# Gated cross-attention layer followed by a top-2 mixture-of-experts feed-forward network

A Trainium2 kernel in raw Bass, and a series of changes to it. Each change is traced through the code, then its result is given.

The kernel treats the batch in G groups of T = 4, and in each group runs NE = 9 feed-forward steps: the shared expert at k = 0 and eight routed experts. At each step the PE computes gate and up products from fp16 high and low halves, ACT and the DVE form the hidden values, ACT and Pool split them again into `hid_hi` and `hid_lo` in NBUF = 3 slots, and down writes one of two y_ps banks that add_y adds into x_all. The attention, normalisation and routing of group g + 1 are interleaved with the steps of group g. Every compute engine has its own program with a prologue, a loop over G - 1 groups and a last body. Semaphores that only count upward order the engines, and y_in_ps and y_added also count one startup use of y_ps[0] for the transposed weights.

## The inputs

The reference program's inputs, by name, type and shape:

~~~text
x: float32 [32, 128, 128]
ctx_1024: float32 [32, 77, 128]
g_xattn: float32 [1]
g_ffn: float32 [1]
L0_xattn_W: float32 [128, 256]
L0_xattn_b: float32 [128]
L0_xattn_gamma: float32 [128]
L0_xattn_beta: float32 [128]
L0_ffn_gate_w: float32 [128, 8]
L0_ffn_w_gate: float32 [8, 128, 256]
L0_ffn_w_up: float32 [8, 128, 256]
L0_ffn_w_down: float32 [8, 256, 128]
L0_ffn_ws_gate: float32 [128, 256]
L0_ffn_ws_up: float32 [128, 256]
L0_ffn_ws_down: float32 [256, 128]
~~~

## The kernel

This version passes the check below.

~~~python
from contextlib import ExitStack
import concourse.bass as bass
from concourse import mybir
ALU = mybir.AluOpType
ACT = mybir.ActivationFunctionType
AX = mybir.AxisListType
F32 = mybir.dt.float32
F16 = mybir.dt.float16
P = 128
LN_EPS = 1e-5
TOPK_EPS = 1e-20
ACT_SCALE = 64.0
W_SCALE = 64.0
HID_SCALE = 4.0
def flamingo_gated_layer(nc, x, ctx_kv, g_xattn, g_ffn, W, b, gamma, beta,
                         gate_w, w_gate, w_up, w_down, ws_gate, ws_up, ws_down, out):
    B, S, H = x.shape
    V = ctx_kv.shape[1]
    E, _, D = w_gate.shape
    assert S == P and H == P and D == 2 * P
    T = 4
    G = B // T
    TH = T * H
    TV = T * V
    NE = E + 1
    C = D // P
    UNITS = C * NE
    NBUF = 3
    with ExitStack() as stack:
        def sb(name, shape, dt=F32):
            return stack.enter_context(nc.sbuf_tensor(name, shape, dt))
        def ps(name, shape):
            return stack.enter_context(nc.psum_tensor(name, shape, F32))
        def sem(name):
            return stack.enter_context(nc.semaphore(name))
        ident = sb("ident", [P, P])
        w_rows = sb("w_rows", [P, 2 * H])
        w_ctx_T = sb("w_ctx_T", [P, H])
        w_qry_T = sb("w_qry_T", [P, H])
        gain = sb("gain", [P, TH])
        shift = sb("shift", [P, TH])
        g_raw = sb("g_raw", [P, 2])
        g_tanh = sb("g_tanh", [P, 2])
        ffn_gain = sb("ffn_gain", [P, 1])
        first_code = sb("first_code", [P, T, E])
        w_f32 = sb("w_f32", [P, NE, 3, D])
        w_hi = sb("w_hi", [P, NE, 3, D], F16)
        w_lo = sb("w_lo", [P, NE, 3, D], F16)
        gw_f32 = sb("gw_f32", [P, E])
        gw_hi = sb("gw_hi", [P, E], F16)
        gw_lo = sb("gw_lo", [P, E], F16)
        x_all = sb("x_all", [P, B * H])
        hT_hi = sb("hT_hi", [P, B * S], F16)
        hT_lo = sb("hT_lo", [P, B * S], F16)
        ctx_in = sb("ctx_in", [V, T, H])
        stats = sb("stats", [P, T, 6])
        mean2 = sb("mean2", [P, T])
        mean = sb("mean", [P, T])
        half_diff = sb("half_diff", [P, T])
        sq_sum = sb("sq_sum", [P, T])
        var_eps = sb("var_eps", [P, T])
        rstd = sb("rstd", [P, T])
        minus_half = sb("minus_half", [P, T])
        xn = sb("xn", [P, TH])
        qT = sb("qT", [P, TH])
        cT = sb("cT", [P, TV])
        neg_max = sb("neg_max", [P, T])
        attn = sb("attn", [P, T, V])
        attn_sum = sb("attn_sum", [P, T])
        attn_rec = sb("attn_rec", [P, T])
        attnT = sb("attnT", [V + 1, TH])
        ctxW = sb("ctxW", [V + 1, TH])
        pn = sb("pn", [P, TH])
        pg = sb("pg", [P, TH])
        xs = sb("xs", [P, TH])
        x1 = sb("x1", [P, TH])
        hn = sb("hn", [P, TH])
        logit = sb("logit", [P, T, E])
        top = sb("top", [P, T])
        code = sb("code", [P, T, E])
        best = sb("best", [P, T])
        one1 = sb("one1", [P, T, E])
        logit2 = sb("logit2", [P, T, E])
        one2 = sb("one2", [P, T, E])
        picked = sb("picked", [P, T, E])
        below_top = sb("below_top", [P, T, E])
        expo = sb("expo", [P, T, E])
        chosen = sb("chosen", [P, T, E])
        sum_all = sb("sum_all", [P, T])
        sum_two = sb("sum_two", [P, T])
        weight = sb("weight", [P, T, E])
        silu = sb("silu", [P, C, TH])
        hid = sb("hid", [P, C, TH])
        hid_hi = sb("hid_hi", [P, NBUF, C, TH], F16)
        hid_lo = sb("hid_lo", [P, NBUF, C, TH], F16)
        gate_ps = [ps(f"gate_ps{c}", [P, TH]) for c in range(C)]
        up_ps = [ps(f"up_ps{c}", [P, TH]) for c in range(C)]
        y_ps = [ps(f"y_ps{i}", [P, TH]) for i in range(2)]
        bank_a = ps("bank_a", [P, 512])
        bank_b = ps("bank_b", [P, 512])
        x_in = sem("x_in")
        x_rest_in = sem("x_rest_in")
        ctx_landed = sem("ctx_landed")
        small_in = sem("small_in")
        w_chunks = [(0, 1), (1, 3), (3, 6), (6, 9)]
        w_in = [sem(f"w_in{i}") for i in range(len(w_chunks))]
        ident_ready = sem("ident_ready")
        consts_ready = sem("consts_ready")
        tanh_ready = sem("tanh_ready")
        gain_ready = sem("gain_ready")
        w_hi_ready = sem("w_hi_ready")
        w_lo_ready = sem("w_lo_ready")
        dve_step = sem("dve_step")
        pool_step = sem("pool_step")
        var_ready = sem("var_ready")
        rstd_ready = sem("rstd_ready")
        xn_ready = sem("xn_ready")
        xT_in_ps = sem("xT_in_ps")
        ctxT_in_ps = sem("ctxT_in_ps")
        qT_ready = sem("qT_ready")
        cT_ready = sem("cT_ready")
        score_in_ps = sem("score_in_ps")
        ctxW_in_ps = sem("ctxW_in_ps")
        max_ready = sem("max_ready")
        ctxW_ready = sem("ctxW_ready")
        exp_ready = sem("exp_ready")
        attn_ready = sem("attn_ready")
        attnT_in_ps = sem("attnT_in_ps")
        attnT_ready = sem("attnT_ready")
        proj_in_ps = sem("proj_in_ps")
        pn_ready = sem("pn_ready")
        x1_ready = sem("x1_ready")
        hn_ready = sem("hn_ready")
        hT_in_ps = sem("hT_in_ps")
        hT_hi_ready = sem("hT_hi_ready")
        hT_lo_ready = sem("hT_lo_ready")
        logit_in_ps = sem("logit_in_ps")
        logit_read = sem("logit_read")
        below_ready = sem("below_ready")
        expo_ready = sem("expo_ready")
        gate_in_ps = sem("gate_in_ps")
        up_in_ps = sem("up_in_ps")
        silu_ready = sem("silu_ready")
        hid_ready = sem("hid_ready")
        hid_hi_ready = sem("hid_hi_ready")
        hid_lo_ready = sem("hid_lo_ready")
        y_in_ps = sem("y_in_ps")
        y_added = sem("y_added")
        stored = sem("stored")
        x_d = x.rearrange("b p h -> p b h")
        out_d = out.rearrange("b p h -> p b h")
        ctx_d = ctx_kv.rearrange("b v h -> v b h")
        x_v = x_all[:, :].rearrange("p (b h) -> p b h", h=H)
        block = stack.enter_context(nc.Block())
        def tile_cols(t, n=H):
            return slice(t * n, (t + 1) * n)
        def parts(t, e):
            return w_hi[:, e, t, :], w_lo[:, e, t, :]
        @block.sync
        def _(sp):
            sp.dma_start(x_v[:, 0:T, :], x_d[:, 0:T, :]).then_inc(x_in, 16)
            sp.dma_start(ctx_in[:, :, :], ctx_d[:, 0:T, :]).then_inc(ctx_landed, 16)
            sp.dma_start(w_rows[:, :], W).then_inc(small_in, 16)
            sp.dma_start(g_raw[:, 0:1], g_xattn.partition_broadcast(P)).then_inc(small_in, 16)
            sp.dma_start(g_raw[:, 1:2], g_ffn.partition_broadcast(P)).then_inc(small_in, 16)
            sp.dma_start(gw_f32[:, :], gate_w).then_inc(small_in, 16)
            for t in range(T):
                sp.dma_start(gain[:, tile_cols(t)], gamma.partition_broadcast(P)).then_inc(small_in, 16)
                sp.dma_start(shift[:, tile_cols(t)], beta.partition_broadcast(P)).then_inc(small_in, 16)
                sp.dma_start(ctxW[V:V + 1, tile_cols(t)], b.unsqueeze(0)).then_inc(small_in, 16)
            sp.dma_start(x_v[:, T:B, :], x_d[:, T:B, :]).then_inc(x_rest_in, 16)
            def load_ctx(a):
                sp.wait_ge(ctxT_in_ps, a)
                sp.dma_start(ctx_in[:, :, :], ctx_d[:, bass.ts(a, T), :]).then_inc(ctx_landed, 16)
            def store(g):
                sp.wait_ge(y_added, 1 + NE * (g + 1))
                sp.dma_start(out_d[:, bass.ts(g, T), :], x_v[:, bass.ts(g, T), :]).then_inc(stored, 16)
            load_ctx(1)
            with sp.Fori(0, G - 2) as g:
                load_ctx(g + 2)
                store(g)
            store(G - 2)
            store(G - 1)
            sp.wait_ge(stored, 16 * G)
        @block.gpsimd
        def _(pool):
            pool.memset(ident[:, :], 0.0).then_inc(pool_step, 1)
            for e in range(E):
                last = pool.memset(first_code[:, :, e:e + 1], float(E - e))
            last.then_inc(consts_ready, 1)
            pool.memset(minus_half[:, :], -0.5).then_inc(consts_ready, 1)
            pool.memset(attnT[:, :], 1.0).then_inc(consts_ready, 1)
            pool.wait_ge(consts_ready, 3)
            pool.wait_ge(pool_step, 1)
            pool.affine_select(out=ident[:, :], in_=ident[:, :], compare_op=ALU.not_equal, fill=1.0,
                               base=0, pattern=[[-1, P]], channel_multiplier=1).then_inc(ident_ready, 1)
            def rstd_pow(a, n):
                pool.wait_ge(var_ready, 3 * a + n + 1)
                pool.tensor_tensor(rstd[:, :], var_eps[:, :], minus_half[:, :], ALU.pow).then_inc(rstd_ready, 1)
            def residual(a):
                k = 1 + 2 * a
                if isinstance(a, int) and a == 0:
                    pool.wait_ge(gain_ready, 2)
                    pool.wait_ge(x_in, 16)
                pool.tensor_tensor(xs[:, :], x_all[:, bass.ts(a, TH)], shift[:, :], ALU.add).then_inc(pool_step, 1)
                pool.wait_ge(pn_ready, a + 1)
                pool.tensor_tensor(pg[:, :], pn[:, :], gain[:, :], ALU.mult).then_inc(pool_step, 1)
                pool.wait_ge(pool_step, k + 2)
                if not (isinstance(a, int) and a == 0):
                    pool.wait_ge(y_added, 1 + NE * (a - 1) + 1)
                pool.tensor_tensor(x1[:, :], xs[:, :], pg[:, :], ALU.add).then_inc(x1_ready, 1)
            def hid_low(g, k, c):
                s = NE * g + k
                u = C * s + c
                pool.wait_ge(hid_hi_ready, u + 1)
                pool.tensor_tensor(hid_lo[:, k % NBUF, c, :], hid[:, c, :], hid_hi[:, k % NBUF, c, :],
                                   ALU.subtract).then_inc(hid_lo_ready, 1)
            rstd_pow(0, 0)
            rstd_pow(0, 1)
            residual(0)
            rstd_pow(0, 2)
            hid_low(0, 0, 0)
            def body(g, last=False):
                for k in range(1, NE if last else NE + 1):
                    hid_low(g, k - 1, 1)
                    if not last:
                        if k == 1:
                            rstd_pow(g + 1, 0)
                        if k == 5:
                            rstd_pow(g + 1, 1)
                        if k == 6:
                            residual(g + 1)
                        if k == 7:
                            rstd_pow(g + 1, 2)
                    hid_low(g, k, 0)
                if last:
                    hid_low(g, NE - 1, 1)
            pool.wait_ge(x_rest_in, 16)
            with pool.Fori(0, G - 1) as g:
                body(g)
            body(G - 1, last=True)
        @block.scalar
        def _(act):
            for n, (lo, hi) in enumerate(w_chunks):
                if lo == 0:
                    act.dma_start(w_f32[:, 0, 0, :], ws_gate).then_inc(w_in[n], 16)
                    act.dma_start(w_f32[:, 0, 1, :], ws_up).then_inc(w_in[n], 16)
                    act.dma_start(w_f32[:, 0, 2, :],
                                  ws_down.rearrange("(p c) h -> p (c h)", c=C)).then_inc(w_in[n], 16)
                else:
                    act.dma_start(w_f32[:, lo:hi, 0, :],
                                  w_gate[lo - 1:hi - 1].rearrange("e h d -> h e d")).then_inc(w_in[n], 16)
                    act.dma_start(w_f32[:, lo:hi, 1, :],
                                  w_up[lo - 1:hi - 1].rearrange("e h d -> h e d")).then_inc(w_in[n], 16)
                    act.dma_start(w_f32[:, lo:hi, 2, :],
                                  w_down[lo - 1:hi - 1].rearrange("e (p c) h -> p e (c h)", c=C)).then_inc(w_in[n], 16)
            act.wait_ge(small_in, 16 * (4 + 3 * T))
            act.activation(g_tanh[:, :], g_raw[:, :], ACT.Tanh).then_inc(tanh_ready, 1)
            def evac_T(a):
                act.wait_ge(xT_in_ps, a + 1)
                if not (isinstance(a, int) and a == 0):
                    act.wait_ge(proj_in_ps, a)
                act.copy(qT[:, :], bank_a[:, :]).then_inc(qT_ready, 1)
                act.wait_ge(ctxT_in_ps, a + 1)
                act.copy(cT[:, :], bank_b[:, 0:TV]).then_inc(cT_ready, 1)
            def softmax_exp(a):
                act.wait_ge(max_ready, a + 1)
                for t in range(T):
                    ins = act.activation(attn[:, t, :], bank_a[:, tile_cols(t, V)], ACT.Exp,
                                         bias=neg_max[:, t:t + 1], accum_out=attn_sum[:, t:t + 1])
                ins.then_inc(exp_ready, 1)
            def evac_attnT(a):
                act.wait_ge(attnT_in_ps, a + 1)
                if isinstance(a, int) and a == 0:
                    act.wait_ge(consts_ready, 3)
                act.copy(attnT[0:V, :], bank_a[0:V, :]).then_inc(attnT_ready, 1)
            def hT_high(a):
                act.wait_ge(hT_in_ps, a + 1)
                act.copy(hT_hi[:, bass.ts(a, TH)], bank_a[:, :]).then_inc(hT_hi_ready, 1)
            def route_exp(a):
                act.wait_ge(below_ready, a + 1)
                act.activation(expo[:, :, :], below_top[:, :, :], ACT.Exp).then_inc(expo_ready, 1)
            def silu_unit(g, k, c):
                s = NE * g + k
                u = C * s + c
                act.wait_ge(gate_in_ps, u + 1)
                if not isinstance(u, int):
                    act.wait_ge(hid_ready, u - 1)
                act.activation(silu[:, c, :], gate_ps[c][:, :], ACT.Silu,
                               scale=1.0 / (ACT_SCALE * W_SCALE)).then_inc(silu_ready, 1)
            def hid_high(g, k, c):
                s = NE * g + k
                u = C * s + c
                act.wait_ge(hid_ready, u + 1)
                if not isinstance(s, int) or s >= NBUF:
                    act.wait_ge(y_in_ps, 1 + NE * g + max(k - NBUF + 1, 0))
                act.copy(hid_hi[:, k % NBUF, c, :], hid[:, c, :]).then_inc(hid_hi_ready, 1)
            evac_T(0)
            act.wait_ge(w_in[0], 48)
            act.mul(w_hi[:, 0, :, :], w_f32[:, 0, :, :], W_SCALE).then_inc(w_hi_ready, 1)
            act.mul(gw_hi[:, :], gw_f32[:, :], W_SCALE).then_inc(w_hi_ready, 1)
            softmax_exp(0)
            evac_attnT(0)
            for n, (lo, hi) in enumerate(w_chunks[1:]):
                act.wait_ge(w_in[n + 1], 48)
                for e in range(lo, hi):
                    act.mul(w_hi[:, e, :, :], w_f32[:, e, :, :], W_SCALE).then_inc(w_hi_ready, 1)
            hT_high(0)
            route_exp(0)
            silu_unit(0, 0, 0)
            silu_unit(0, 0, 1)
            hid_high(0, 0, 0)
            def body(g, last=False):
                for k in range(1, NE if last else NE + 1):
                    silu_unit(g, k, 0)
                    hid_high(g, k - 1, 1)
                    if not last:
                        if k == 2:
                            evac_T(g + 1)
                        if k == 3:
                            softmax_exp(g + 1)
                        if k == 4:
                            evac_attnT(g + 1)
                        if k == 8:
                            hT_high(g + 1)
                    silu_unit(g, k, 1)
                    hid_high(g, k, 0)
                    if k == NE:
                        route_exp(g + 1)
                if last:
                    hid_high(g, NE - 1, 1)
            with act.Fori(0, G - 1) as g:
                body(g)
            body(G - 1, last=True)
        @block.vector
        def _(dve):
            chain = {"base": 0, "n": 0}
            def link(ins):
                chain["n"] += 1
                ins.then_inc(dve_step, 1)
                dve.wait_ge(dve_step, chain["base"] + chain["n"])
            def norm_stats(src, scale=1.0):
                for t in range(T):
                    ins = dve.bn_stats(stats[:, t, :], src(t))
                link(ins)
                m_even, m_odd = stats[:, :, 1], stats[:, :, 4]
                dve.tensor_tensor(mean2[:, :], m_even, m_odd, ALU.add)
                dve.tensor_tensor(half_diff[:, :], m_even, m_odd, ALU.subtract)
                link(dve.tensor_tensor(sq_sum[:, :], stats[:, :, 2], stats[:, :, 5], ALU.add))
                dve.tensor_scalar(mean[:, :], mean2[:, :], 0.5, None, ALU.mult)
                link(dve.tensor_tensor(half_diff[:, :], half_diff[:, :], half_diff[:, :], ALU.mult))
                link(dve.scalar_tensor_tensor(out=sq_sum[:, :], in0=half_diff[:, :], scalar=H / 4,
                                              in1=sq_sum[:, :], op0=ALU.mult, op1=ALU.add))
                dve.tensor_scalar(var_eps[:, :], sq_sum[:, :], 1.0 / (H * scale * scale),
                                  LN_EPS / (scale * scale), ALU.mult, ALU.add).then_inc(var_ready, 1)
            def normalise(dst, src):
                for t in range(T):
                    ins = dve.tensor_scalar(dst[:, tile_cols(t)], src(t), mean[:, t:t + 1],
                                            rstd[:, t:t + 1], ALU.subtract, ALU.mult)
                return ins
            def x_tile(a):
                return lambda t: x_all[:, bass.ds(a * TH + t * H, H)]
            def norm_x(a):
                dve.wait_ge(rstd_ready, 3 * a + 1)
                if not (isinstance(a, int) and a == 0):
                    dve.wait_ge(xT_in_ps, a)
                normalise(xn, x_tile(a)).then_inc(xn_ready, 1)
            def row_max(a):
                dve.wait_ge(score_in_ps, a + 1)
                dve.tensor_reduce(neg_max[:, :], bank_a[:, 0:TV].rearrange("p (t v) -> p t v", v=V),
                                  AX.X, ALU.max, negate=True).then_inc(max_ready, 1)
            def evac_ctxW(a):
                dve.wait_ge(ctxW_in_ps, a + 1)
                dve.tensor_copy(ctxW[0:V, :], bank_b[0:V, :]).then_inc(ctxW_ready, 1)
            def attn_div(a):
                dve.wait_ge(exp_ready, a + 1)
                link(dve.reciprocal(attn_rec[:, :], attn_sum[:, :]))
                for t in range(T):
                    ins = dve.tensor_scalar(attn[:, t, :], attn[:, t, :], attn_rec[:, t:t + 1], None, ALU.mult)
                ins.then_inc(attn_ready, 1)
            def proj_tile(t):
                return bank_b[:, tile_cols(t)]
            def x1_tile(t):
                return x1[:, tile_cols(t)]
            def stats_proj(a):
                dve.wait_ge(proj_in_ps, a + 1)
                norm_stats(proj_tile)
            def norm_proj(a):
                dve.wait_ge(rstd_ready, 3 * a + 2)
                normalise(pn, proj_tile).then_inc(pn_ready, 1)
            def stats_x1(a):
                dve.wait_ge(x1_ready, a + 1)
                norm_stats(x1_tile, ACT_SCALE)
            def norm_x1(a):
                dve.wait_ge(rstd_ready, 3 * a + 3)
                if not (isinstance(a, int) and a == 0):
                    dve.wait_ge(hT_in_ps, a)
                normalise(hn, x1_tile).then_inc(hn_ready, 1)
            def hT_low(a):
                dve.wait_ge(hT_hi_ready, a + 1)
                cols = bass.ts(a, TH)
                dve.tensor_tensor(hT_lo[:, cols], bank_a[:, :], hT_hi[:, cols],
                                  ALU.subtract).then_inc(hT_lo_ready, 1)
            def over(v):
                return v[:, :].unsqueeze(2).to_broadcast([P, T, E])
            def route_pick(a):
                dve.wait_ge(logit_in_ps, a + 1)
                dve.tensor_scalar(logit[:, :, :], bank_b[:, 0:T * E].rearrange("p (t e) -> p t e", e=E),
                                  1.0 / (ACT_SCALE * W_SCALE), None, ALU.mult).then_inc(logit_read, 1)
                dve.wait_ge(logit_read, a + 1)
                link(dve.tensor_reduce(top[:, :], logit[:, :, :], AX.X, ALU.max))
                dve.tensor_tensor(below_top[:, :, :], logit[:, :, :], over(top),
                                  ALU.subtract).then_inc(below_ready, 1)
                link(dve.tensor_tensor(code[:, :, :], logit[:, :, :], over(top), ALU.is_ge))
                link(dve.tensor_tensor(code[:, :, :], code[:, :, :], first_code[:, :, :], ALU.mult))
                link(dve.tensor_reduce(best[:, :], code[:, :, :], AX.X, ALU.max))
                link(dve.tensor_tensor(one1[:, :, :], first_code[:, :, :], over(best), ALU.is_equal))
                link(dve.scalar_tensor_tensor(out=logit2[:, :, :], in0=one1[:, :, :], scalar=-1e30,
                                              in1=logit[:, :, :], op0=ALU.mult, op1=ALU.add))
                link(dve.tensor_reduce(top[:, :], logit2[:, :, :], AX.X, ALU.max))
                link(dve.tensor_tensor(code[:, :, :], logit2[:, :, :], over(top), ALU.is_ge))
                link(dve.tensor_tensor(code[:, :, :], code[:, :, :], first_code[:, :, :], ALU.mult))
                link(dve.tensor_reduce(best[:, :], code[:, :, :], AX.X, ALU.max))
                link(dve.tensor_tensor(one2[:, :, :], first_code[:, :, :], over(best), ALU.is_equal))
                link(dve.tensor_tensor(picked[:, :, :], one1[:, :, :], one2[:, :, :], ALU.add))
            def route_weights(a):
                dve.wait_ge(expo_ready, a + 1)
                dve.tensor_reduce(sum_all[:, :], expo[:, :, :], AX.X, ALU.add)
                link(dve.tensor_tensor(chosen[:, :, :], expo[:, :, :], picked[:, :, :], ALU.mult))
                link(dve.tensor_reduce(sum_two[:, :], chosen[:, :, :], AX.X, ALU.add))
                link(dve.scalar_tensor_tensor(out=sum_two[:, :], in0=sum_all[:, :], scalar=TOPK_EPS,
                                              in1=sum_two[:, :], op0=ALU.mult, op1=ALU.add))
                link(dve.reciprocal(sum_two[:, :], sum_two[:, :]))
                link(dve.tensor_scalar(sum_two[:, :], sum_two[:, :], ffn_gain[:, 0:1], None, ALU.mult))
                link(dve.tensor_tensor(weight[:, :, :], chosen[:, :, :], over(sum_two), ALU.mult))
            def hid_unit(g, k, c):
                s = NE * g + k
                u = C * s + c
                dve.wait_ge(up_in_ps, u + 1)
                dve.wait_ge(silu_ready, u + 1)
                if not isinstance(u, int) or u >= C:
                    dve.wait_ge(hid_lo_ready, u - 1)
                dve.scalar_tensor_tensor(out=hid[:, c, :], in0=up_ps[c][:, :],
                                         scalar=HID_SCALE / (ACT_SCALE * W_SCALE), in1=silu[:, c, :],
                                         op0=ALU.mult, op1=ALU.mult).then_inc(hid_ready, 1)
            def add_y(g, k):
                s = NE * g + k
                dve.wait_ge(y_in_ps, 1 + s + 1)
                dve.wait_ge(y_added, 1 + s)
                if k == 0:
                    ins = dve.scalar_tensor_tensor(out=x_all[:, bass.ts(g, TH)], in0=y_ps[0][:, :],
                                                   scalar=ffn_gain[:, 0:1], in1=x1[:, :], op0=ALU.mult, op1=ALU.add)
                else:
                    for t in range(T):
                        xt = x_tile(g)(t)
                        ins = dve.scalar_tensor_tensor(out=xt, in0=y_ps[k % 2][:, tile_cols(t)],
                                                       scalar=weight[:, t, k - 1:k], in1=xt,
                                                       op0=ALU.mult, op1=ALU.add)
                ins.then_inc(y_added, 1)
            dve.wait_ge(x_in, 16)
            norm_stats(x_tile(0))
            norm_x(0)
            dve.wait_ge(tanh_ready, 1)
            dve.tensor_scalar(gain[:, :], gain[:, :], g_tanh[:, 0:1], None, ALU.mult).then_inc(gain_ready, 1)
            dve.tensor_scalar(shift[:, :], shift[:, :], g_tanh[:, 0:1], None, ALU.mult).then_inc(gain_ready, 1)
            link(dve.tensor_scalar(ffn_gain[:, :], g_tanh[:, 1:2], 1.0 / (HID_SCALE * W_SCALE), None, ALU.mult))
            dve.wait_ge(y_in_ps, 1)
            dve.tensor_copy(w_ctx_T[:, :], y_ps[0][:, 0:H])
            dve.tensor_copy(w_qry_T[:, :], y_ps[0][:, H:2 * H]).then_inc(y_added, 1)
            def weight_low(dst, src, high, n):
                dve.wait_ge(w_hi_ready, n)
                return dve.scalar_tensor_tensor(out=dst, in0=src, scalar=W_SCALE, in1=high,
                                                op0=ALU.mult, op1=ALU.subtract)
            weight_low(w_lo[:, 0, :, :].rearrange("p a d -> p (a d)"), w_f32[:, 0, :, :].rearrange("p a d -> p (a d)"),
                       w_hi[:, 0, :, :].rearrange("p a d -> p (a d)"), 1).then_inc(w_lo_ready, 1)
            weight_low(gw_lo[:, :], gw_f32[:, :], gw_hi[:, :], 2).then_inc(w_lo_ready, 1)
            row_max(0)
            evac_ctxW(0)
            attn_div(0)
            stats_proj(0)
            norm_proj(0)
            stats_x1(0)
            norm_x1(0)
            for e in range(1, NE):
                weight_low(w_lo[:, e, :, :].rearrange("p a d -> p (a d)"),
                           w_f32[:, e, :, :].rearrange("p a d -> p (a d)"),
                           w_hi[:, e, :, :].rearrange("p a d -> p (a d)"), 2 + e).then_inc(w_lo_ready, 1)
            hT_low(0)
            route_pick(0)
            dve.wait_ge(x_rest_in, 16)
            hid_unit(0, 0, 0)
            hid_unit(0, 0, 1)
            def body(g, last=False):
                for k in range(1, NE if last else NE + 1):
                    if k == 1:
                        route_weights(g)
                    hid_unit(g, k, 0)
                    if not last:
                        if k == 1:
                            norm_stats(x_tile(g + 1))
                        if k == 3:
                            row_max(g + 1)
                            evac_ctxW(g + 1)
                        if k == 4:
                            attn_div(g + 1)
                        if k == 5:
                            stats_proj(g + 1)
                        if k == 7:
                            stats_x1(g + 1)
                        if k == 8:
                            hT_low(g + 1)
                    hid_unit(g, k, 1)
                    if not last:
                        if k == 1:
                            norm_x(g + 1)
                        if k == 5:
                            norm_proj(g + 1)
                        if k == 7:
                            norm_x1(g + 1)
                    add_y(g, k - 1)
                    if k == NE:
                        route_pick(g + 1)
                if last:
                    add_y(g, NE - 1)
            before = chain["n"]
            per_body = 31
            with dve.Fori(0, G - 1) as g:
                chain["base"], chain["n"] = before + g * per_body, 0
                body(g)
                assert chain["n"] == per_body, chain["n"]
            chain["base"], chain["n"] = before + (G - 1) * per_body, 0
            body(G - 1, last=True)
        @block.tensor
        def _(pe):
            def transpose_in(a):
                pe.wait_ge(xn_ready, a + 1)
                if not (isinstance(a, int) and a == 0):
                    pe.wait_ge(hT_lo_ready, a)
                for t in range(T):
                    ins = pe.transpose(bank_a[:, tile_cols(t)], xn[:, tile_cols(t)], ident[:, :])
                ins.then_inc(xT_in_ps, 1)
                pe.wait_ge(ctx_landed, 16 * (a + 1))
                if not (isinstance(a, int) and a == 0):
                    pe.wait_ge(logit_read, a)
                for t in range(T):
                    ins = pe.transpose(bank_b[:, tile_cols(t, V)], ctx_in[:, t, :], ident[0:V, 0:V])
                ins.then_inc(ctxT_in_ps, 1)
            def scores(a):
                pe.wait_ge(qT_ready, a + 1)
                pe.wait_ge(cT_ready, a + 1)
                for t in range(T):
                    ins = pe.matmul(bank_a[:, tile_cols(t, V)], qT[:, tile_cols(t)], cT[:, tile_cols(t, V)],
                                    start=True, stop=True)
                ins.then_inc(score_in_ps, 1)
                for t in range(T):
                    ins = pe.matmul(bank_b[0:V, tile_cols(t)], cT[:, tile_cols(t, V)], w_ctx_T[:, :],
                                    start=True, stop=True)
                ins.then_inc(ctxW_in_ps, 1)
            def transpose_attn(a):
                pe.wait_ge(attn_ready, a + 1)
                for t in range(T):
                    ins = pe.transpose(bank_a[0:V, tile_cols(t)], attn[:, t, :], ident[:, :])
                ins.then_inc(attnT_in_ps, 1)
            def project(a):
                pe.wait_ge(attnT_ready, a + 1)
                pe.wait_ge(ctxW_ready, a + 1)
                for t in range(T):
                    pe.matmul(bank_b[:, tile_cols(t)], attnT[:, tile_cols(t)], ctxW[:, tile_cols(t)],
                              start=True, stop=False)
                    ins = pe.matmul(bank_b[:, tile_cols(t)], qT[:, tile_cols(t)], w_qry_T[:, :],
                                    start=False, stop=True)
                ins.then_inc(proj_in_ps, 1)
            def transpose_h(a):
                pe.wait_ge(hn_ready, a + 1)
                for t in range(T):
                    ins = pe.transpose(bank_a[:, tile_cols(t)], hn[:, tile_cols(t)], ident[:, :])
                ins.then_inc(hT_in_ps, 1)
            def route_logits(a):
                pe.wait_ge(hT_lo_ready, a + 1)
                for t in range(T):
                    cols = bass.ds(a * TH + t * S, S)
                    o = bank_b[:, tile_cols(t, E)]
                    pe.matmul(o, hT_hi[:, cols], gw_hi[:, :], start=True, stop=False)
                    pe.matmul(o, hT_hi[:, cols], gw_lo[:, :], start=False, stop=False)
                    ins = pe.matmul(o, hT_lo[:, cols], gw_hi[:, :], start=False, stop=True)
                ins.then_inc(logit_in_ps, 1)
            def gate_up(g, k, c):
                s = NE * g + k
                u = C * s + c
                cols = bass.ts(g + 1 if k == NE else g, TH)
                if k == NE and c == 0:
                    pe.wait_ge(hT_lo_ready, g + 2)
                e = k % NE
                for part, bank, free, done in ((0, gate_ps[c], silu_ready, gate_in_ps),
                                               (1, up_ps[c], hid_ready, up_in_ps)):
                    wh, wl = parts(part, e)
                    if not isinstance(u, int) or u >= C:
                        pe.wait_ge(free, u - 1)
                    pe.matmul(bank[:, :], wh[:, c:D:C], hT_hi[:, cols], start=True, stop=False)
                    pe.matmul(bank[:, :], wh[:, c:D:C], hT_lo[:, cols], start=False, stop=False)
                    pe.matmul(bank[:, :], wl[:, c:D:C], hT_hi[:, cols], start=False,
                              stop=True).then_inc(done, 1)
            def down(g, k):
                s = NE * g + k
                wh, wl = parts(2, k)
                o = y_ps[k % 2]
                pe.wait_ge(hid_lo_ready, C * (s + 1))
                pe.wait_ge(y_added, 1 + (s if k == 0 else s - 1))
                for t in range(T):
                    for c in range(C):
                        hh = hid_hi[:, k % NBUF, c, tile_cols(t)]
                        hl = hid_lo[:, k % NBUF, c, tile_cols(t)]
                        pe.matmul(o[:, tile_cols(t)], hh, wh[:, tile_cols(c, P)], start=(c == 0), stop=False)
                        pe.matmul(o[:, tile_cols(t)], hh, wl[:, tile_cols(c, P)], start=False, stop=False)
                        ins = pe.matmul(o[:, tile_cols(t)], hl, wh[:, tile_cols(c, P)], start=False,
                                        stop=(c == C - 1))
                ins.then_inc(y_in_ps, 1)
            pe.wait_ge(ident_ready, 1)
            pe.wait_ge(small_in, 16 * (4 + 3 * T))
            pe.transpose(y_ps[0][:, 0:H], w_rows[:, 0:H], ident[:, :])
            pe.transpose(y_ps[0][:, H:2 * H], w_rows[:, H:2 * H], ident[:, :]).then_inc(y_in_ps, 1)
            transpose_in(0)
            pe.wait_ge(y_added, 1)
            scores(0)
            transpose_attn(0)
            project(0)
            transpose_h(0)
            pe.wait_ge(w_lo_ready, 1 + NE)
            route_logits(0)
            gate_up(0, 0, 0)
            gate_up(0, 0, 1)
            def body(g, last=False):
                for k in range(1, NE if last else NE + 1):
                    gate_up(g, k, 0)
                    if not last:
                        if k == 2:
                            transpose_in(g + 1)
                        if k == 3:
                            scores(g + 1)
                        if k == 4:
                            transpose_attn(g + 1)
                        if k == 5:
                            project(g + 1)
                        if k == 8:
                            transpose_h(g + 1)
                        if k == 9:
                            route_logits(g + 1)
                    gate_up(g, k, 1)
                    down(g, k - 1)
                if last:
                    down(g, NE - 1)
            with pe.Fori(0, G - 1) as g:
                body(g)
            body(G - 1, last=True)
_INS = ["x", "ctx_1024", "g_xattn", "g_ffn", "L0_xattn_W", "L0_xattn_b", "L0_xattn_gamma", "L0_xattn_beta",
        "L0_ffn_gate_w", "L0_ffn_w_gate", "L0_ffn_w_up", "L0_ffn_w_down", "L0_ffn_ws_gate", "L0_ffn_ws_up",
        "L0_ffn_ws_down"]
def kernel(**inputs):
    import numpy as _np
    import concourse.bacc as _bacc
    from concourse import mybir as _mybir
    from concourse.bass_utils import run_bass_kernel_spmd as _run
    nc = _bacc.Bacc("TRN2", target_bir_lowering=False, num_devices=1)
    arrays, args = {}, []
    for name in _INS:
        a = _np.ascontiguousarray(inputs[name])
        arrays[f"in_{name}"] = a
        args.append(nc.dram_tensor(f"in_{name}", a.shape, _mybir.dt.from_np(a.dtype), kind="ExternalInput").ap())
    shape = inputs["x"].shape
    args.append(nc.dram_tensor("out_0", shape, _mybir.dt.float32, kind="ExternalOutput").ap())
    flamingo_gated_layer(nc, *args)
    r = _run(nc, [arrays], core_ids=[0])
    return r.results[0]["out_0"]
~~~

## The check

Each version is built for the chip and then run in the instruction-level simulator with its race detector on. The run must end, and the outputs must be finite and agree with the reference within bounds. A version can fail by a data race (a PSUM bank conflict among them), a semaphore race, a deadlock, NaN or inf, wrong values, a read of memory that it has not written, or a refusal by the build. The simulator fills memory that was never written with NaN and refuses most reads of bytes that still belong to an earlier tile.

## Change 1, to the kernel above

~~~diff
--- before.py
+++ after.py
@@ -272,7 +272,7 @@
             def evac_attnT(a):
                 act.wait_ge(attnT_in_ps, a + 1)
                 if isinstance(a, int) and a == 0:
-                    act.wait_ge(consts_ready, 3)
+                    act.wait_ge(consts_ready, 2)
                 act.copy(attnT[0:V, :], bank_a[0:V, :]).then_inc(attnT_ready, 1)
             def hT_high(a):
                 act.wait_ge(hT_in_ps, a + 1)
@@ -293,7 +293,7 @@
                 u = C * s + c
                 act.wait_ge(hid_ready, u + 1)
                 if not isinstance(s, int) or s >= NBUF:
-                    act.wait_ge(y_in_ps, 1 + NE * g + max(k - NBUF + 1, 0))
+                    act.wait_ge(y_in_ps, NE * g + max(k - NBUF + 1, 0))
                 act.copy(hid_hi[:, k % NBUF, c, :], hid[:, c, :]).then_inc(hid_hi_ready, 1)
             evac_T(0)
             act.wait_ge(w_in[0], 48)
~~~

The change lowers by one the count of consts_ready that evac_attnT(0) waits for and the count of y_in_ps that hid_high waits for before rewriting a slot. Two things are to be checked: whether the memset of attnT always finishes before evac_attnT(0) writes attnT[0:V, :], and whether hid_high overwrites a slot of hid_hi only after the down call NBUF steps earlier has read it.

Pool gives consts_ready three increments, the memset of attnT last, so a count of 2 can come before that memset ends. Pool passes `pool.wait_ge(consts_ready, 3)` before it issues the affine_select that raises ident_ready. The PE passes `pe.wait_ge(ident_ready, 1)` ahead of transpose_attn(0), and evac_attnT(0) waits for attnT_in_ps at 1. The memset has therefore ended before ACT writes attnT[0:V, :].

y_in_ps gets one increment from the startup transposes and one per down, so down of step s - 3 is proved by s - 1. NE = 9 is a multiple of NBUF = 3, so that step last used the slot. At k = 0 and 1 hid_high asks for 9g, which is s and s - 1. For k >= 2 it asks for s - 2, one short.

There `act.wait_ge(hid_ready, u + 1)` decides. The DVE issues hid_unit of step s after add_y of step s - 2, which passed `dve.wait_ge(y_in_ps, 1 + s + 1)`, a count of s for that step. Down through step s - 2 has ended, so the slot is free.

Verdict: it passes the check.

Result: the version passed the check.

## Change 2, on top of change 1

~~~diff
--- before.py
+++ after.py
@@ -272,7 +272,7 @@
             def evac_attnT(a):
                 act.wait_ge(attnT_in_ps, a + 1)
                 if isinstance(a, int) and a == 0:
-                    act.wait_ge(consts_ready, 2)
+                    act.wait_ge(consts_ready, 3)
                 act.copy(attnT[0:V, :], bank_a[0:V, :]).then_inc(attnT_ready, 1)
             def hT_high(a):
                 act.wait_ge(hT_in_ps, a + 1)
@@ -445,8 +445,9 @@
                                          op0=ALU.mult, op1=ALU.mult).then_inc(hid_ready, 1)
             def add_y(g, k):
                 s = NE * g + k
-                dve.wait_ge(y_in_ps, 1 + s + 1)
-                dve.wait_ge(y_added, 1 + s)
+                dve.wait_ge(y_in_ps, s + 1)
+                if not isinstance(s, int) or s > 0:
+                    dve.wait_ge(y_added, s)
                 if k == 0:
                     ins = dve.scalar_tensor_tensor(out=x_all[:, bass.ts(g, TH)], in0=y_ps[0][:, :],
                                                    scalar=ffn_gain[:, 0:1], in1=x1[:, :], op0=ALU.mult, op1=ALU.add)
~~~

The change puts the consts_ready wait of evac_attnT(0) back to 3, lowers both counts awaited in add_y by one, and omits the y_added wait where s is the Python integer 0. Two things are to be checked: whether y_in_ps at s + 1 means that down for step s has finished writing y_ps, and whether y_added at s means that the previous add_y has finished writing x_all.

The startup transposes give y_in_ps its first increment, and each down adds one on its last matmul. After down of step s the count is s + 2, so s + 1 is already reached after down of step s - 1. add_y(0, 0) waits for 1, which the startup transposes alone supply. Before it the DVE has waited in hid_unit(0, 1, 1) for up_in_ps at 4, raised by gate_up(0, 1, 1), and the PE issues down(0, 0) only after that. The DVE can read y_ps[0] while the matmuls of down(0, 0) write it. That puts two engines on one bank, a collision by the Trainium skill's page "PSUM — Partial Sum Buffer".

y_added has one increment from the startup copies, so s proves add_y only through step s - 2. At step 1, add_y reads x_all with the write of add_y(0, 0) unproved. This second fault needs step 1, and step 0 meets the bank first. The consts_ready count of 3 is reached by three memsets. The unordered read of y_ps[0] is a data race.

Verdict: it fails with a data race.

Result: the version failed with a data race.

~~~text
PsumBankConflict: PSUM bank conflict (core 0): DVE READ(y_ps0) and the earlier PE WRITE(y_ps0) both use PSUM bank 4, partitions 0-31, and nothing orders them: the earlier instruction is PE instruction #94 and engine DVE is only synchronized with PE instructions through #70. Two engines may not access one 2048-byte PSUM bank within the same 32-partition quadrant at the same time, reads included and whether or not their bytes overlap (here partitions 0-127 on PE and 0-127 on DVE): the bank is one single-ported RAM per partition and the hardware does not arbitrate. On trn2 the NEFF runs to completion and NRT reports TRAINIUM_NC_ERROR_TYPE_PSUM_COLLISION (NRT_EXEC_COMPLETED_WITH_ERR, code 1004), a colliding read can return corrupted data and a colliding Activation or DVE write is mostly dropped; measured for every pairing of a PE write, an Activation read or write and a DVE read or write in one block, clean across quadrants and across banks. Order the two with a semaphore wait, or put them on different banks. (neuron-cc's scheduler fences such pairs, in a pass concourse does not run; Tile serializes the accesses to each PSUM bank.)
[cut]
~~~

## Change 3, to the kernel above

~~~diff
--- before.py
+++ after.py
@@ -605,7 +605,11 @@
                 wh, wl = parts(2, k)
                 o = y_ps[k % 2]
                 pe.wait_ge(hid_lo_ready, C * (s + 1))
-                pe.wait_ge(y_added, 1 + (s if k == 0 else s - 1))
+                if k == 0:
+                    if not isinstance(s, int):
+                        pe.wait_ge(y_added, s)
+                elif not isinstance(s, int) or s >= 2:
+                    pe.wait_ge(y_added, s - 1)
                 for t in range(T):
                     for c in range(C):
                         hh = hid_hi[:, k % NBUF, c, tile_cols(t)]
~~~

The change lowers by one the y_added count that down waits for, and omits the wait where s is a Python integer and k == 0 or s < 2. Two things are to be checked: whether down(g, 0), the last group included, writes y_ps[0] only after the previous group's final add_y has read it, and whether down at k >= 1 writes y_ps[k % 2] only after add_y(g, k - 2).

y_ps[0] is last read before down(g, 0) by add_y(g - 1, 8), step s - 1 with s = 9g. The startup copies add one to y_added, so that read is proved at s + 1; the loop asks for s and the last group for nothing. down(g, 0) also waits for hid_lo_ready at 2(s + 1), hence for hid_low(g, 0, 1) and hid_high(g, 0, 1). ACT issues that hid_high after route_exp(g), which waits for below_ready at g + 1. The DVE raises it in route_pick(g), behind add_y(g - 1, 8) on a queue that is strict FIFO by the Trainium skill's page "PSUM — Partial Sum Buffer". This covers g = G - 1 too. For g = 0, `pe.wait_ge(y_added, 1)` before scores(0) covers the startup copies.

For k >= 1 the count s - 1 proves add_y through step s - 3. At k = 1 that is add_y(g - 1, 7), the last reader of y_ps[1]. For k >= 2, hid_lo_ready at 2(s + 1) requires hid_unit(g, k, 1), which the DVE issues after add_y(g, k - 2). The bank is free.

Verdict: it passes the check.

Result: the version passed the check.

## Change 4, on top of change 3

~~~diff
--- before.py
+++ after.py
@@ -108,6 +108,8 @@
         consts_ready = sem("consts_ready")
         tanh_ready = sem("tanh_ready")
         gain_ready = sem("gain_ready")
+        w_T_in_ps = sem("w_T_in_ps")
+        w_T_ready = sem("w_T_ready")
         w_hi_ready = sem("w_hi_ready")
         w_lo_ready = sem("w_lo_ready")
         dve_step = sem("dve_step")
@@ -168,12 +170,12 @@
                 sp.dma_start(gain[:, tile_cols(t)], gamma.partition_broadcast(P)).then_inc(small_in, 16)
                 sp.dma_start(shift[:, tile_cols(t)], beta.partition_broadcast(P)).then_inc(small_in, 16)
                 sp.dma_start(ctxW[V:V + 1, tile_cols(t)], b.unsqueeze(0)).then_inc(small_in, 16)
-            sp.dma_start(x_v[:, T:B, :], x_d[:, T:B, :]).then_inc(x_rest_in, 16)
+            sp.dma_start(x_v[:, T:B, :], x_d[:, T:B, :]).then_inc(x_in, 16)
             def load_ctx(a):
                 sp.wait_ge(ctxT_in_ps, a)
                 sp.dma_start(ctx_in[:, :, :], ctx_d[:, bass.ts(a, T), :]).then_inc(ctx_landed, 16)
             def store(g):
-                sp.wait_ge(y_added, 1 + NE * (g + 1))
+                sp.wait_ge(y_added, NE * (g + 1))
                 sp.dma_start(out_d[:, bass.ts(g, T), :], x_v[:, bass.ts(g, T), :]).then_inc(stored, 16)
             load_ctx(1)
             with sp.Fori(0, G - 2) as g:
@@ -188,9 +190,8 @@
             for e in range(E):
                 last = pool.memset(first_code[:, :, e:e + 1], float(E - e))
             last.then_inc(consts_ready, 1)
-            pool.memset(minus_half[:, :], -0.5).then_inc(consts_ready, 1)
+            pool.memset(minus_half[:, :], -0.5)
             pool.memset(attnT[:, :], 1.0).then_inc(consts_ready, 1)
-            pool.wait_ge(consts_ready, 3)
             pool.wait_ge(pool_step, 1)
             pool.affine_select(out=ident[:, :], in_=ident[:, :], compare_op=ALU.not_equal, fill=1.0,
                                base=0, pattern=[[-1, P]], channel_multiplier=1).then_inc(ident_ready, 1)
@@ -207,7 +208,7 @@
                 pool.tensor_tensor(pg[:, :], pn[:, :], gain[:, :], ALU.mult).then_inc(pool_step, 1)
                 pool.wait_ge(pool_step, k + 2)
                 if not (isinstance(a, int) and a == 0):
-                    pool.wait_ge(y_added, 1 + NE * (a - 1) + 1)
+                    pool.wait_ge(y_added, NE * (a - 1) + 1)
                 pool.tensor_tensor(x1[:, :], xs[:, :], pg[:, :], ALU.add).then_inc(x1_ready, 1)
             def hid_low(g, k, c):
                 s = NE * g + k
@@ -235,7 +236,7 @@
                     hid_low(g, k, 0)
                 if last:
                     hid_low(g, NE - 1, 1)
-            pool.wait_ge(x_rest_in, 16)
+            pool.wait_ge(x_in, 32)
             with pool.Fori(0, G - 1) as g:
                 body(g)
             body(G - 1, last=True)
@@ -272,7 +273,7 @@
             def evac_attnT(a):
                 act.wait_ge(attnT_in_ps, a + 1)
                 if isinstance(a, int) and a == 0:
-                    act.wait_ge(consts_ready, 3)
+                    act.wait_ge(consts_ready, 2)
                 act.copy(attnT[0:V, :], bank_a[0:V, :]).then_inc(attnT_ready, 1)
             def hT_high(a):
                 act.wait_ge(hT_in_ps, a + 1)
@@ -293,7 +294,7 @@
                 u = C * s + c
                 act.wait_ge(hid_ready, u + 1)
                 if not isinstance(s, int) or s >= NBUF:
-                    act.wait_ge(y_in_ps, 1 + NE * g + max(k - NBUF + 1, 0))
+                    act.wait_ge(y_in_ps, NE * g + max(k - NBUF + 1, 0))
                 act.copy(hid_hi[:, k % NBUF, c, :], hid[:, c, :]).then_inc(hid_hi_ready, 1)
             evac_T(0)
             act.wait_ge(w_in[0], 48)
@@ -464,9 +465,9 @@
             dve.tensor_scalar(gain[:, :], gain[:, :], g_tanh[:, 0:1], None, ALU.mult).then_inc(gain_ready, 1)
             dve.tensor_scalar(shift[:, :], shift[:, :], g_tanh[:, 0:1], None, ALU.mult).then_inc(gain_ready, 1)
             link(dve.tensor_scalar(ffn_gain[:, :], g_tanh[:, 1:2], 1.0 / (HID_SCALE * W_SCALE), None, ALU.mult))
-            dve.wait_ge(y_in_ps, 1)
+            dve.wait_ge(w_T_in_ps, 1)
             dve.tensor_copy(w_ctx_T[:, :], y_ps[0][:, 0:H])
-            dve.tensor_copy(w_qry_T[:, :], y_ps[0][:, H:2 * H]).then_inc(y_added, 1)
+            dve.tensor_copy(w_qry_T[:, :], y_ps[0][:, H:2 * H]).then_inc(w_T_ready, 1)
             def weight_low(dst, src, high, n):
                 dve.wait_ge(w_hi_ready, n)
                 return dve.scalar_tensor_tensor(out=dst, in0=src, scalar=W_SCALE, in1=high,
@@ -487,7 +488,7 @@
                            w_hi[:, e, :, :].rearrange("p a d -> p (a d)"), 2 + e).then_inc(w_lo_ready, 1)
             hT_low(0)
             route_pick(0)
-            dve.wait_ge(x_rest_in, 16)
+            dve.wait_ge(x_in, 32)
             hid_unit(0, 0, 0)
             hid_unit(0, 0, 1)
             def body(g, last=False):
@@ -622,9 +623,9 @@
             pe.wait_ge(ident_ready, 1)
             pe.wait_ge(small_in, 16 * (4 + 3 * T))
             pe.transpose(y_ps[0][:, 0:H], w_rows[:, 0:H], ident[:, :])
-            pe.transpose(y_ps[0][:, H:2 * H], w_rows[:, H:2 * H], ident[:, :]).then_inc(y_in_ps, 1)
+            pe.transpose(y_ps[0][:, H:2 * H], w_rows[:, H:2 * H], ident[:, :]).then_inc(w_T_in_ps, 1)
             transpose_in(0)
-            pe.wait_ge(y_added, 1)
+            pe.wait_ge(w_T_ready, 1)
             scores(0)
             transpose_attn(0)
             project(0)
~~~

The change gives the startup weight transposes and copies their own semaphores, adjusts several y_added and y_in_ps waits, merges x_rest_in into x_in, and drops one consts_ready increment and wait. Two things are to be checked: whether the y_in_ps and y_added counts that add_y awaits can be reached in time, and whether x_in at 16 means that the first x load has landed in full.

y_in_ps is now raised only by down and y_added only by add_y, yet add_y keeps `dve.wait_ge(y_added, 1 + s)`. add_y(0, 0) waits for a 1 that add_y itself must supply, so it would block for ever. x_in gets 16 from each of two loads with 17 loads queued between them. The count of 16 does not by itself exclude a mix, but a mix needs one SDMA engine to be past those 17 loads and its share of the second before another ends the first.

Another read needs no such lead. `pool.memset(minus_half[:, :], -0.5)` increments nothing, and Pool's wait on consts_ready is gone. Pool then waits for pool_step at 1, from the memset of ident, and for var_ready at 1, which the DVE raises from x alone. rstd_pow(0, 0) reads minus_half unordered with its memset, in Pool's prologue, long before add_y(0, 0).

The Trainium skill's "GPSIMD Engine Reference" places the chip's hazard between different Q7 cores; each core here reads partitions it wrote, so this read breaks the detector's rule alone. It is a data race.

Verdict: it fails with a data race.

Result: the version failed with a data race.

~~~text
RaceCondition: Single-core race (core 0)
READ(minus_half) without proper synchronization with prior op WRITE(minus_half) which is Pool instruction #14, but this READ is only synchronized with Pool instructions through #5.
Prior Instruction I-124 :  PL Memset out=[dt.float32@minus_half_set:[[4, 128], [1, 4]]] mode=Const constant=3204448256 
Current Instruction I-131 :  PL TensorTensor wait:S[var_ready]>=1 out=[dt.float32@rstd_set:[[4, 128], [1, 4]]] in=[dt.float32@var_eps_set:[[4, 128], [1, 4]], dt.float32@minus_half_set:[[4, 128], [1, 4]]] op=AluOpType.pow  update:S[rstd_ready]++1
~~~

## Change 5, to the kernel above

~~~diff
--- before.py
+++ after.py
@@ -173,7 +173,7 @@
                 sp.wait_ge(ctxT_in_ps, a)
                 sp.dma_start(ctx_in[:, :, :], ctx_d[:, bass.ts(a, T), :]).then_inc(ctx_landed, 16)
             def store(g):
-                sp.wait_ge(y_added, 1 + NE * (g + 1))
+                sp.wait_ge(y_added, NE * (g + 1))
                 sp.dma_start(out_d[:, bass.ts(g, T), :], x_v[:, bass.ts(g, T), :]).then_inc(stored, 16)
             load_ctx(1)
             with sp.Fori(0, G - 2) as g:
~~~

The change lowers by one the count of y_added that store waits for before it sends a group of x_all to the output. Two things are to be checked: whether y_added at NE * (g + 1) means that add_y(g, NE - 1) has finished writing x_all, and whether store(G - 1), which no load_ctx precedes directly, reads x_all only after the last add_y.

y_added gets one increment from the startup copy into w_qry_T and one from each add_y. After add_y(g, 8), the ninth of its group, the count is 1 + 9(g + 1). The count 9(g + 1) that store now awaits is reached after add_y(g, 7). For g = 0 that is 9, and add_y(0, 8) itself waits with `dve.wait_ge(y_added, 1 + s)` for the same 9, so one increment releases both.

In the SP loop load_ctx(g + 2) stands before store(g), and it waits for ctxT_in_ps at g + 2. The PE raises that in transpose_in(g + 1) at k = 2 of body g, long before add_y(g, 8). The DMA of store(0) then reads the four tiles of x_all that add_y(0, 8) rewrites, while add_y waits on y_in_ps and y_added and not on stored. This is a data race, and the output can lack the last expert's term.

store(G - 1) waits for 9G and is released after add_y(G - 1, 7), so it has the same fault. Group 0 meets it first, inside the loop.

Verdict: it fails with a data race.

Result: the version failed with a data race.

~~~text
RaceCondition: Single-core race (core 0)
WRITE(x_all) without proper synchronization with prior op READ(x_all) that updates stored to 16, but this WRITE only waited on stored >= 0. The prior op is SDMA packets on HWDGE queue of SP (qSPDynamicHW) engines 0,1,2,3,4,5,6,7,8,9,10,11,12,13,14,15 (#20 on engine 0).
Prior Instruction I-105 :  SP DMACopy out=[dt.float32@out_0_set:R[SP_tmp_97][[128, 128], [16384, 4], [1, 128]], R64[SP_bcreg1_lo:SP_bcreg1_hi]] in=[dt.float32@x_all_set:R[SP_tmp_103][[4096, 128], [128, 4], [1, 128]], R64[SP_bcreg1_lo:SP_bcreg1_hi]] queue=qSPDynamicHW mode=Copy oob_is_err=True cce_op=AluOpType.bypass single_packet=False ant_dge_precooked=True  update:S[stored]+=16
[cut]
~~~
